# A change to a kernel

A Trainium2 kernel in raw Bass. Each change is traced through the code before it is run; then its result is given, and at the end why.

## The inputs

From the reference program:

~~~python
kernel_name = 'mk_xattn_ffn_d2_seqx_r4_cdb3c2'
~~~

The reference program's inputs, by name, type and shape:

~~~text
x: float32 [32, 128, 1024]
ctx_4096: float32 [32, 128, 1024]
L0_ffn_W_base: float32 [1024, 1024]
L0_ffn_b_base: float32 [1024]
L0_ffn_W_router: float32 [8, 1024]
L0_ffn_A_stack: float32 [8, 16, 1024]
L0_ffn_B_stack: float32 [8, 1024, 16]
L1_xattn_Wq: float32 [128, 128]
L1_xattn_bq: float32 [128]
L1_xattn_Wk: float32 [128, 128]
L1_xattn_bk: float32 [128]
L1_xattn_Wv: float32 [128, 128]
L1_xattn_bv: float32 [128]
L1_xattn_Wo: float32 [128, 128]
L1_xattn_bo: float32 [128]
L1_ffn_A: float32 [4, 16, 1024]
L1_ffn_B: float32 [4, 1024, 16]
L1_ffn_Wr: float32 [4, 1024]
~~~

## The kernel

This version passes the check below. Parts that the changes do not touch are left out, as marked.

~~~python
import math
from contextlib import ExitStack
import numpy as np
import concourse.bass as bass
from concourse import mybir
F32 = mybir.dt.float32
I32 = mybir.dt.int32
F16 = mybir.dt.float16
BF16 = mybir.dt.bfloat16
ALU = mybir.AluOpType
ACT = mybir.ActivationFunctionType
AX_X = mybir.AxisListType.X
P = 128
# ... lines 14 to 23 left out
        self.sem = sem
        self.per = per
    def after(self, b, k=None):
        return b * self.per + (self.per if k is None else k)
def spectral_tables():
# ... lines 29 to 33 left out
    odd = 2.0 * np.pi * np.outer(t, k + 0.5) / n
# ... lines 35 to 70 left out
def first(b):
    return isinstance(b, int) and b == 0
# ... lines 73 to 77 left out
def build(nc, x, ctx_in, spectra, identity, band, parity, base_w, base_b, ra0, b0, wqkvo, biases,
          ra1, b1, out):
    BATCH, _, D = x.shape
    KT = D // P
    HALF = D // 2
    E0, E1 = 8, 4
    RANK = 16
    SCALE0, SCALE1 = 32.0 / RANK, 16.0 / math.sqrt(16.0)
    HEADS, WINDOW = 8, 16
    HD = P // HEADS
    QB = 16
    NBLK = D // QB
    KEYS = 2 * QB
    PAD = WINDOW // 2
    NG = 4
    GB = NBLK // NG
    GW = GB * QB
# ... lines 95 to 98 left out
    with ctx:
        def sb(name, shape, dt=F32):
            return ctx.enter_context(nc.sbuf_tensor(name, shape, dt))
        small = sb("small", [P, 256])
        small_used = []
        def little(*shape):
            at, size = sum(small_used), math.prod(shape)
# ... lines 106 to 109 left out
        def signal(name, per=1):
            return Signal(ctx.enter_context(nc.semaphore(name)), per)
        tab = sb("tab", [P, 12, P])
        ident = sb("ident", [P, P])
# ... lines 114 to 116 left out
        par = sb("par", [P, 2])
        w_base_h = sb("w_base_h", [P, KT, D], F16)
        w_base_l = sb("w_base_l", [P, KT, D], F16)
        bias_base = sb("bias_base", [P, D])
        w_ra0_h = sb("w_ra0_h", [P, KT, E0 + P], F16)
        w_ra0_l = sb("w_ra0_l", [P, KT, E0 + P], F16)
        w_b0 = sb("w_b0", [P, D])
        w_att = sb("w_att", [P, 4, P])
        bias_att = sb("bias_att", [P, 4])
        w_ra1 = sb("w_ra1", [P, KT, E1 + E1 * RANK])
        w_b1 = sb("w_b1", [E1 * RANK, D])
        x_a = sb("x_a", [P, D])
        x_res = sb("x_res", [P, D])
        ctx_a = sb("ctx_a", [P, D])
        xn_a = sb("xn_a", [P, D])
        wt = xn_a
        q_spec = sb("q_spec", [P, D])
        w_odd = q_spec
        v_b = sb("v_b", [P, D])
        v_c = sb("v_c", [P, D])
        rest = sb("rest", [P, KT, P])
# ... lines 138 to 144 stand in the diff
        neg_max = sb("neg_max", [P, KT])
        psum_w = sb("psum_w", [P, KT])
        rec_w = sb("rec_w", [P, KT])
        x_b = sb("x_b", [P, D])
        ctx_b = sb("ctx_b", [P, D])
        xn_b = sb("xn_b", [P, D])
        even_words = sb("even_words", [P, D])
        xt_h = even_words[:, :].bitcast(F16)[:, 0:D]
        xt_l = even_words[:, :].bitcast(F16)[:, D:2 * D]
        k_h = sb("k_h", [P, D + 2 * PAD], F16)
        k_l = sb("k_l", [P, D + 2 * PAD], F16)
        v_pad = sb("v_pad", [P, D + 2 * PAD])
        q_diag = sb("q_diag", [P, NBLK, P])
        v_diag = sb("v_diag", [P, NBLK, 2, P // 2])
        x_c = sb("x_c", [P, D])
# ... lines 160 to 173 stand in the diff
        lg_mark = [little(16) for n in range(2)]
        lg_neg = [little(1) for n in range(2)]
        lg_exp = [little(E0) for n in range(2)]
        gate = [little(E0) for n in range(2)]
        gate_sum = [little(1) for n in range(2)]
        gate_rec = [little(1) for n in range(2)]
        mid = [sb(f"mid{n}", [P, [P, E1 * RANK][n]]) for n in range(2)]
        mid_t = [sb(f"mid_t{n}", [[P, E1 * RANK][n], P]) for n in range(2)]
# ... lines 182 to 188 left out
        idle_pool = little(1)
# ... lines 190 to 195 left out
        pc = psum("pc", 2)
        pa_lo, pa_hi = flat(pa[:, 0:2, :]), flat(pa[:, 2:4, :])
        pb_all, pc_all = flat(pb[:, :, :]), flat(pc[:, :, :])
        MID_AT = 256
        tab_in = signal("tab_in")
# ... lines 201 to 203 left out
        diag_set = signal("diag_set")
# ... lines 205 to 210 left out
        out_done = signal("out_done", 16)
# ... lines 212 to 215 left out
        mm_vb = signal("mm_vb")
        mm_vc = signal("mm_vc")
        mm_q = signal("mm_q")
# ... lines 219 to 225 stand in the diff
        negmax_out = signal("negmax_out", 2)
        ninth_found = signal("ninth_found")
        ninth_gone = signal("ninth_gone", KT)
        exp_out = signal("exp_out", KT)
        prob_masked = signal("prob_masked", KT)
        rec_out = signal("rec_out")
        prob_out = signal("prob_out")
# ... lines 233 to 243 left out
        tr_x = [signal(f"tr_x{n}", 2) for n in range(2)]
# ... lines 245 to 255 left out
        x2_moved = signal("x2_moved")
        x4_out = signal("x4_out")
# ... lines 258 to 261 left out
        kl_out = signal("kl_out")
        vh_out = signal("vh_out")
        vl_out = signal("vl_out")
# ... lines 265 to 272 stand in the diff
        sc_exp = signal("sc_exp", NG)
        sum_out = signal("sum_out", NG)
        srec_out = signal("srec_out", NG)
        p_out = signal("p_out", NG)
        ph_out = signal("ph_out", NG)
        pl_out = signal("pl_out", NG)
        pt_out = signal("pt_out", NG)
        mm_av = signal("mm_av", NG)
        av_out = signal("av_out", 2 * NG)
        mm_o = signal("mm_o")
        x3_out = signal("x3_out")
        tables = [(tab, spectra), (ident, identity), (band_mask, band), (par, parity)]
        consts = [(w_b0, b0), (w_att, wqkvo), (bias_att, biases), (w_ra1, ra1), (w_b1, b1)]
        TABLES_IN = 16 * len(tables)
# ... lines 287 to 289 left out
        base_f32 = v_diag[:, :, :, :].rearrange("p n a c -> p (n a c)")
        ra0_f32 = q_diag[:, :, :].rearrange("p n c -> p (n c)")[:, 0:KT * (E0 + P)]
# ... lines 292 to 296 left out
        def _(sp):
            def load_x(b):
                if not first(b):
                    sp.wait_ge(ln_out[0].sem, ln_out[0].after(b - 1))
                sp.dma_start(x_a[:, :], x[b]).then_inc(x_in.sem, 16)
            def load_x_res(b):
                if not first(b):
                    sp.wait_ge(x1_out.sem, x1_out.after(b - 1))
                sp.dma_start(x_res[:, :], x[b]).then_inc(xres_in.sem, 16)
            def load_ctx_a(b):
                if not first(b):
                    sp.wait_ge(mm_co.sem, mm_co.after(b - 1))
                sp.dma_start(ctx_a[:, :], ctx_in[b]).then_inc(ctxa_in.sem, 16)
            def load_ctx_b(b):
                if not first(b):
                    sp.wait_ge(mm_v.sem, mm_v.after(b - 1))
# ... lines 313 to 319 stand in the diff
            for place, source in tables[1:]:
                sp.dma_start(place[:], source).then_inc(tab_in.sem, 16)
            sp.dma_start(base_f32, base_w.rearrange("p k n -> p (k n)")).then_inc(w_in.sem, 16)
            sp.dma_start(ra0_f32, ra0.rearrange("p k n -> p (k n)")).then_inc(w_in.sem, 16)
            for place, source in consts:
                sp.dma_start(place[:], source).then_inc(const_in.sem, 16)
            sp.dma_start(bias_base[:, :], base_b.partition_broadcast(P)).then_inc(const_in.sem, 16)
# ... lines 327 to 329 left out
            def step(i, do_a, do_x, do_c):
                if do_a:
                    load_ctx_a(i + 1)
                if do_x:
                    load_x(i + 2)
                if not first(i):
                    load_ctx_b(i)
                if do_c:
                    store(i - 2)
                if do_a:
                    load_x_res(i + 1)
            step(0, True, True, False)
            step(1, True, True, False)
            with sp.Fori(2, BATCH - 2) as i:
                step(i, True, True, True)
            step(BATCH - 2, True, False, True)
            step(BATCH - 1, False, False, True)
            store(BATCH - 2)
            store(BATCH - 1)
            sp.wait_ge(out_done.sem, out_done.after(BATCH - 1))
        @block.tensor
        def _(pe):
            mm = nc.tensor.matmul
            def project(place, n, moving, lhsT):
                for h in range(2):
                    last = mm(place[:, n + h, :], lhsT, moving[:, h * HALF:(h + 1) * HALF],
                              start=True, stop=True)
                return last
            def a_context(b):
                pe.wait_ge(ctxa_in.sem, ctxa_in.after(b))
                if not first(b):
                    pe.wait_ge(prod_o.sem, prod_o.after(b - 1))
                project(pa, 0, ctx_a, tab[:, FWD_B, :]).then_inc(mm_vb.sem, 1)
                if not first(b):
                    pe.wait_ge(x1_out.sem, x1_out.after(b - 1))
                project(pa, 2, ctx_a, tab[:, FWD_C, :]).then_inc(mm_vc.sem, 1)
            def a_query(b):
                pe.wait_ge(vb_out.sem, vb_out.after(b))
                pe.wait_ge(ln_out[0].sem, ln_out[0].after(b))
# ... lines 369 to 374 stand in the diff
                    mm(place, c1[:, j * P:(j + 1) * P], tab[:, CORR_1, :], start=True, stop=False)
                    last = mm(place, c2[:, j * P:(j + 1) * P], tab[:, CORR_2, :], start=False, stop=True)
                    if j % 4 == 3:
                        last.then_inc(mm_corr.sem, 1)
            def a_weights(b):
                pe.wait_ge(prob_out.sem, prob_out.after(b))
                pe.wait_ge(vc_out.sem, vc_out.after(b))
                for j in range(KT):
                    place = pa[:, 2 + j // 4, (j % 4) * P:(j % 4 + 1) * P]
                    last = nc.tensor.transpose(place, prob[:, j, :], ident[:, :])
# ... lines 385 to 388 left out
                project(pa, 2, wt, tab[:, ODD_A, :]).then_inc(mm_wo.sem, 1)
                project(pa, 0, wt, tab[:, FWD_A, :]).then_inc(mm_we.sem, 1)
            def a_odd(b):
                pe.wait_ge(wo_out.sem, wo_out.after(b))
                project(pa, 2, ctx_a, tab[:, ODD_B, :]).then_inc(mm_bo.sem, 1)
                pe.wait_ge(prod_e.sem, prod_e.after(b))
                project(pa, 0, ctx_a, tab[:, ODD_C, :]).then_inc(mm_co.sem, 1)
# ... lines 396 to 404 left out
            def rows_to_features(b, n, ln, source, place):
                pe.wait_ge(ln_out[ln].sem, ln_out[ln].after(b))
                if n == 0:
                    if not first(b):
                        pe.wait_ge(ql_out.sem, ql_out.after(b - 1))
                else:
                    pe.wait_ge(x3_out.sem, x3_out.after(b))
                for j in range(KT):
                    last = nc.tensor.transpose(place[:, j // 4, (j % 4) * P:(j % 4 + 1) * P],
                                               source[:, j * P:(j + 1) * P], ident[:, :])
                    if j % 4 == 3:
                        last.then_inc(tr_x[n].sem, 1)
# ... lines 417 to 426 left out
            def b_base(b, h):
                if h == 0:
                    pe.wait_ge(midt_out[0].sem, midt_out[0].after(b))
                for j in range(KT):
                    cols = slice(j * P, (j + 1) * P)
                    for m, (rows, weights) in enumerate(((xt_h, w_base_h), (xt_h, w_base_l), (xt_l, w_base_h))):
                        mm(pb[:, h, :], rows[:, cols], weights[:, j, h * HALF:(h + 1) * HALF],
# ... lines 434 to 439 left out
            def b_mid(b):
                pe.wait_ge(mid_out[0].sem, mid_out[0].after(b))
                nc.tensor.transpose(pb[:, 0, MID_AT:MID_AT + P], mid[0][:, :], ident[:, :])\
                    .then_inc(tr_mid[0].sem, 1)
            def b_keys(b):
                pe.wait_ge(ctxb_in.sem, ctxb_in.after(b))
                pe.wait_ge(x2_out.sem, x2_out.after(b))
                project(pb, 0, ctx_b, w_att[:, 1, :]).then_inc(mm_k.sem, 1)
            def b_values(b):
                pe.wait_ge(kl_out.sem, kl_out.after(b))
                project(pb, 0, ctx_b, w_att[:, 2, :]).then_inc(mm_v.sem, 1)
            def b_queries(b):
                pe.wait_ge(ln_out[2].sem, ln_out[2].after(b))
                pe.wait_ge(vl_out.sem, vl_out.after(b))
                project(pb, 0, xn_b, w_att[:, 0, :]).then_inc(mm_qq.sem, 1)
            q_halves = words(q_diag[:, :, :])
# ... lines 456 to 461 stand in the diff
                    pe.wait_ge(sc_in.sem, sc_in.after(b, g))
                mm(pc[:, 0, :], ident_bf[:, :], band_bf[:, :].unsqueeze(1).to_broadcast([P, GB, KEYS]),
                   start=True, stop=False)
                for i in range(GB):
                    blk = g * GB + i
                    place = pc[:, 0, i * KEYS:(i + 1) * KEYS]
                    keys = slice(blk * QB, blk * QB + KEYS)
                    mm(place, q_halves[:, blk, :, HI], k_h[:, keys], start=False, stop=False)
                    mm(place, q_halves[:, blk, :, HI], k_l[:, keys], start=False, stop=False)
                    last = mm(place, q_halves[:, blk, :, LO], k_h[:, keys], start=False, stop=(i == GB - 1))
                last.then_inc(mm_sc.sem, 1)
            p_halves = words(sc_t[:, :, :, :])
            v_halves = words(v_diag[:, :, :, :].rearrange("p n a c -> p n (a c)"))
            def c_attend(b, g):
# ... lines 476 to 481 stand in the diff
                    pe.wait_ge(av_out.sem, av_out.after(b, 2 * g))
                for i in range(GB):
                    blk = g * GB + i
                    place = pc[:, 1, i * KEYS:(i + 1) * KEYS]
                    for m, (v_part, p_part) in enumerate(((HI, HI), (HI, LO), (LO, HI))):
                        last = mm(place, v_halves[:, blk, :, v_part], p_halves[:, g % 2, i, :, p_part],
                                  start=(m == 0), stop=(m == 2))
                last.then_inc(mm_av.sem, 1)
# ... lines 490 to 496 stand in the diff
                    last = mm(pc[:, 0, 0:E1 + E1 * RANK], xt_c[:, j * P:(j + 1) * P], w_ra1[:, j, :],
                              start=(j == 0), stop=(j == KT - 1))
                last.then_inc(mm_ra[1].sem, 1)
            def c_mid(b):
                pe.wait_ge(mid_out[1].sem, mid_out[1].after(b))
                nc.tensor.transpose(pc[:, 0, 384:384 + P], ident[:, :], ident[:, :])
                nc.tensor.transpose(pc[0:E1 * RANK, 0, MID_AT:MID_AT + P], mid[1][:, :], ident[:, :])\
                    .then_inc(tr_mid[1].sem, 1)
            def c_delta(b):
                pe.wait_ge(midt_out[1].sem, midt_out[1].after(b))
                for h in range(2):
                    last = mm(pc[:, h, :], mid_t[1][:, :], w_b1[:, h * HALF:(h + 1) * HALF],
                              start=True, stop=True)
                last.then_inc(mm_ffn[1].sem, 1)
            def step(i, do_a, do_b, do_c):
                b, c = i - 1, i - 2
                if do_c:
                    c_scores(c, 0)
                if do_a:
                    a_context(i)
                if do_b:
                    rows_to_features(b, 0, 1, xn_b, pb)
                if do_a:
# ... lines 520 to 560 left out
            pe.wait_ge(tab_in.sem, TABLES_IN)
# ... lines 562 to 572 left out
        def _(act):
            def copy(dst, src):
                return nc.scalar.activation(dst, src, ACT.Copy)
            def a_values(b, n):
                if n == 0:
                    act.wait_ge(mm_vb.sem, mm_vb.after(b))
                    if not first(b):
                        act.wait_ge(mm_agg.sem, mm_agg.after(b - 1))
                    copy(v_b[:, :], pa_lo).then_inc(vb_out.sem, 1)
                else:
                    act.wait_ge(mm_vc.sem, mm_vc.after(b))
                    copy(v_c[:, :], pa_hi).then_inc(vc_out.sem, 1)
            def a_query(b):
                act.wait_ge(mm_q.sem, mm_q.after(b))
                copy(q_spec[:, :], pa_lo).then_inc(q_out.sem, 1)
            def a_exp(b):
                for j in range(KT):
                    if j % 4 == 0:
                        act.wait_ge(negmax_out.sem, negmax_out.after(b, j // 4 + 1))
                    nc.scalar.activation(prob[:, j, :], pa[:, j // 4, (j % 4) * P:(j % 4 + 1) * P], ACT.Exp,
                                         bias=neg_max[:, j:j + 1]).then_inc(exp_out.sem, 1)
            def a_weights(b):
                for h in range(2):
                    act.wait_ge(tr_w.sem, tr_w.after(b, h + 1))
                    copy(wt[:, h * HALF:(h + 1) * HALF], pa[:, 2 + h, :]).then_inc(wt_out.sem, 1)
# ... lines 598 to 603 stand in the diff
            def b_keys(b):
                act.wait_ge(mm_k.sem, mm_k.after(b))
                if not first(b):
                    act.wait_ge(mm_sc.sem, mm_sc.after(b - 1))
                nc.scalar.activation(k_h[:, PAD:PAD + D], pb_all, ACT.Identity, bias=bias_att[:, 1:2])\
                    .then_inc(kh_out.sem, 1)
            v_halves = words(v_pad[:, :])
            def b_values(b):
                act.wait_ge(mm_v.sem, mm_v.after(b))
                nc.scalar.activation(v_halves[:, PAD:PAD + D, HI], pb_all, ACT.Identity,
                                     bias=bias_att[:, 2:3]).then_inc(vh_out.sem, 1)
            def b_value_blocks(b, odd):
                act.wait_ge(vt_out.sem, vt_out.after(b, odd + 1))
                if odd == 0:
# ... lines 618 to 624 stand in the diff
                    copy(place, v_t[odd][rows, :].rearrange("p (m a d) -> p m a d", a=2, d=HD))\
                        .then_inc(vd_out.sem, 1)
            def b_queries(b):
                act.wait_ge(mm_qq.sem, mm_qq.after(b))
                if not first(b):
                    act.wait_ge(pl_out.sem, pl_out.after(b - 1))
                nc.scalar.activation(words(q_hl)[:, :, HI], pb_all, ACT.Identity, bias=bias_att[:, 0:1])\
                    .then_inc(qh_out.sem, 1)
            def b_query_blocks(b, pair):
                if pair == 0:
                    act.wait_ge(ql_out.sem, ql_out.after(b))
                    act.wait_ge(diag_set.sem, 2)
                    if not first(b):
                        act.wait_ge(mm_sc.sem, mm_sc.after(b - 1))
                rows = slice(32 * pair, 32 * pair + 32)
                source = q_hl[rows, :].rearrange("p (n t) -> p n t", t=QB)
                for a in range(2):
                    col = (2 * pair + a) * QB
                    nc.scalar.activation(q_diag[rows, :, col:col + QB], source, ACT.Copy,
                                         scale=par[rows, a:a + 1]).then_inc(qd_out.sem, 1)
            def experts_exp(b, n, experts):
                act.wait_ge(gt[n].sem, gt[n].after(b, 5))
                nc.scalar.activation(lg_exp[n][:, 0:experts], lg[n][:, 0:experts], ACT.Exp,
                                     bias=lg_neg[n][:, :]).then_inc(gt_exp[n].sem, 1)
            def experts_mid(b, n, source, rows):
                act.wait_ge(tr_mid[n].sem, tr_mid[n].after(b))
                copy(mid_t[n][:, :], source[0:rows, 0, MID_AT:MID_AT + P]).then_inc(midt_out[n].sem, 1)
# ... lines 652 to 655 left out
            def c_high(b, g):
                act.wait_ge(p_out.sem, p_out.after(b, g + 1))
                copy(words(p_hl[:, g % 2, :, :])[:, :, :, HI], sc[:, g % 2, :, :]).then_inc(ph_out.sem, 1)
            def c_attended(b, g):
                act.wait_ge(mm_av.sem, mm_av.after(b, g + 1))
                if g == 0 and not first(b):
# ... lines 662 to 668 stand in the diff
                for h in range(2):
                    act.wait_ge(tr_x[1].sem, tr_x[1].after(b, h + 1))
                    copy(xt_c[:, h * HALF:(h + 1) * HALF], pc[:, h, :]).then_inc(xt_out[1].sem, 1)
            def step(i, do_a, do_b, do_c):
                b, c = i - 1, i - 2
                if do_a:
                    a_values(i, 0)
                if do_c:
                    c_exp(c, 0)
                if do_a:
                    a_values(i, 1)
                if do_b:
                    b_features(b)
                if do_a:
                    a_query(i)
                if do_c:
                    c_exp(c, 1)
                    c_high(c, 0)
                if do_b:
                    experts_exp(b, 0, E0)
                if do_c:
                    c_high(c, 1)
                if do_a:
                    a_exp(i)
                if do_c:
                    c_attended(c, 0)
                if do_b:
                    experts_mid(b, 0, pb, P)
                if do_c:
# ... lines 698 to 701 left out
                if do_a:
                    a_weights(i)
                if do_c:
                    c_attended(c, 2)
                    c_high(c, 3)
                if do_b:
                    b_keys(b)
                if do_c:
# ... lines 710 to 730 stand in the diff
            act.wait_ge(w_in.sem, 32)
            for part, whole in ((w_base_h, base_f32), (w_ra0_h, ra0_f32)):
                nc.scalar.activation(part[:, :, :].rearrange("p k n -> p (k n)"), whole, ACT.Copy,
                                     scale=W_SCALE).then_inc(w_hi.sem, 1)
            act.wait_ge(const_in.sem, CONSTS_IN)
            step(1, True, True, False)
            step(2, True, True, True)
            with act.Fori(3, BATCH) as i:
                step(i, True, True, True)
            step(BATCH, False, True, True)
            step(BATCH + 1, False, False, True)
        @block.vector
        def _(dve):
            v = nc.vector
            def layer_norm(b, n, rows, place):
                for h in range(2):
                    v.bn_stats(bn[n][:, h, :], rows[:, h * HALF:(h + 1) * HALF]).then_inc(ln_bn[n].sem, 1)
                dve_wait(dve, ln_bn[n], ln_bn[n].after(b))
                v.bn_aggr(mv[n][:, :], bn[n][:, :, :]).then_inc(ln_mv[n].sem, 1)
                var, t, u, y, steps = rs_v[n], rs_t[n], rs_u[n], rs_y[n], ln_rs[n]
                dve.wait_ge(ln_mv[n].sem, ln_mv[n].after(b))
                v.tensor_scalar(var[:, :], mv[n][:, 1:2], 1e-5, None, ALU.add).then_inc(steps.sem, 1)
                dve.wait_ge(steps.sem, steps.after(b, 1))
                v.tensor_scalar(y[:, :].bitcast(I32), var[:, :].bitcast(I32), -0.5, float(RSQRT_MAGIC),
                                ALU.mult, ALU.add).then_inc(steps.sem, 1)
                for k in range(RSQRT_ROUNDS):
                    at_step = 2 + 4 * k
                    dve.wait_ge(steps.sem, steps.after(b, at_step))
                    v.scalar_tensor_tensor(out=t[:, :], in0=y[:, :], scalar=y[:, :], in1=var[:, :],
                                           op0=ALU.mult, op1=ALU.mult).then_inc(steps.sem, 1)
                    dve.wait_ge(steps.sem, steps.after(b, at_step + 1))
                    v.tensor_scalar(u[:, :], t[:, :], 0.375, -1.25, ALU.mult, ALU.add).then_inc(steps.sem, 1)
                    dve.wait_ge(steps.sem, steps.after(b, at_step + 2))
                    v.tensor_scalar(u[:, :], u[:, :], t[:, :], 1.875, ALU.mult, ALU.add)\
                        .then_inc(steps.sem, 1)
                    dve.wait_ge(steps.sem, steps.after(b, at_step + 3))
                    v.tensor_tensor(y[:, :], y[:, :], u[:, :], ALU.mult).then_inc(steps.sem, 1)
                dve.wait_ge(steps.sem, steps.after(b))
                v.tensor_scalar(place[:, :], rows[:, :], mv[n][:, 0:1], y[:, :],
                                ALU.subtract, ALU.mult).then_inc(ln_out[n].sem, 1)
            def a_norm(b):
                dve.wait_ge(x_in.sem, x_in.after(b))
                if not first(b):
                    dve.wait_ge(mm_we.sem, mm_we.after(b - 1))
# ... lines 775 to 782 stand in the diff
                    dve_wait(dve, mm_corr, mm_corr.after(b, h + 1))
                    for j in range(4 * h, 4 * h + 4):
                        v.max(top8[:, j, :], pa[:, h, (j % 4) * P:(j % 4 + 1) * P]).then_inc(top_found.sem, 1)
# ... lines 786 to 790 left out
                    v.tensor_scalar(neg_max[:, 4 * h:4 * h + 4], top8[:, 4 * h:4 * h + 4, 0], -1.0, None,
                                    ALU.mult).then_inc(negmax_out.sem, 1)
            def a_ninth(b):
                v.tensor_reduce(ninth[:, :, 0], rest[:, :, :], AX_X, ALU.max).then_inc(ninth_found.sem, 1)
                dve_wait(dve, ninth_found, ninth_found.after(b))
                for j in range(KT):
                    v.match_replace(rest[:, j, :], ninth[:, j, :], rest[:, j, :], GONE)\
                        .then_inc(ninth_gone.sem, 1)
            def a_softmax(b):
                dve.wait_ge(exp_out.sem, exp_out.after(b))
                for j in range(KT):
                    dve.wait_ge(ninth_gone.sem, ninth_gone.after(b, j + 1))
                    v.scalar_tensor_tensor(out=prob[:, j, :], in0=rest[:, j, :], scalar=GONE_MAX,
                                           in1=prob[:, j, :], op0=ALU.is_le, op1=ALU.mult,
# ... lines 805 to 814 stand in the diff
                v.tensor_tensor(p2[:, :], pa_lo, v_c[:, :], ALU.mult).then_inc(prod_e.sem, 1)
            def a_products_odd(b):
                dve.wait_ge(mm_bo.sem, mm_bo.after(b))
                dve.wait_ge(wo_out.sem, wo_out.after(b))
                v.tensor_tensor(p3, pa_hi, w_odd[:, :], ALU.mult).then_inc(prod_o.sem, 1)
                dve.wait_ge(mm_co.sem, mm_co.after(b))
                v.tensor_tensor(p4, pa_lo, w_odd[:, :], ALU.mult).then_inc(prod_o.sem, 1)
            def a_residual(b):
                dve.wait_ge(mm_agg.sem, mm_agg.after(b))
                dve.wait_ge(xres_in.sem, xres_in.after(b))
                if not first(b):
                    dve.wait_ge(x2_moved.sem, x2_moved.after(b - 1))
                v.tensor_tensor(x_b[:, :], pa_hi, x_res[:, :], ALU.add).then_inc(x1_out.sem, 1)
            def b_norm(b, n, before):
                dve.wait_ge(before.sem, before.after(b))
                if n == 1:
                    if not first(b):
                        dve.wait_ge(mm_qq.sem, mm_qq.after(b - 1))
                else:
                    dve.wait_ge(tr_x[0].sem, tr_x[0].after(b))
                layer_norm(b, n, x_b, xn_b)
            def b_features(b):
                for h in range(2):
                    cols = slice(h * HALF, (h + 1) * HALF)
# ... lines 839 to 841 left out
            def b_base(b):
                dve.wait_ge(mm_ffn[0].sem, mm_ffn[0].after(b))
                dve.wait_ge(bias_added.sem, bias_added.after(b))
                v.scalar_tensor_tensor(out=x_b[:, :], in0=pb_all, scalar=1.0 / W_SCALE, in1=x_b[:, :],
                                       op0=ALU.mult, op1=ALU.add).then_inc(x2_out.sem, 1)
            v_halves = words(v_pad[:, :])
            def low_half(place, column, high, signal):
                v.scalar_tensor_tensor(out=place, in0=pb_all, scalar=bias_att[:, column:column + 1], in1=high,
                                       op0=ALU.add, op1=ALU.subtract).then_inc(signal.sem, 1)
# ... lines 851 to 861 stand in the diff
                dve.wait_ge(qh_out.sem, qh_out.after(b))
                low_half(words(q_hl)[:, :, LO], 0, words(q_hl)[:, :, HI], ql_out)
            def gates(b, n, source, experts, scale):
                g = gt[n]
                width = experts * RANK
                logit_scale = [1.0 / W_SCALE, 1.0][n]
                dve.wait_ge(mm_ra[n].sem, mm_ra[n].after(b))
                v.tensor_scalar(lg[n][:, 0:experts], source[:, 0, 0:experts], logit_scale, None, ALU.mult)\
# ... lines 870 to 876 left out
                v.tensor_scalar(lg_neg[n][:, :], lg_top[n][:, 0:1], -1.0, None, ALU.mult).then_inc(g.sem, 1)
                dve.wait_ge(g.sem, g.after(b, 5))
                dve.wait_ge(gt_exp[n].sem, gt_exp[n].after(b))
                v.scalar_tensor_tensor(out=gate[n][:, 0:experts], in0=lg_mark[n][:, 0:experts],
                                       scalar=TAKEN_MIN, in1=lg_exp[n][:, 0:experts], op0=ALU.is_ge,
                                       op1=ALU.mult, accum_out=gate_sum[n][:, :]).then_inc(g.sem, 1)
# ... lines 883 to 885 left out
                v.tensor_scalar(gate[n][:, 0:experts], gate[n][:, 0:experts], gate_rec[n][:, :], scale,
                                ALU.mult, ALU.mult).then_inc(g.sem, 1)
                dve.wait_ge(g.sem, g.after(b, 8))
                v.tensor_tensor(mid[n][:, :].rearrange("p (e r) -> p e r", r=RANK),
                                source[:, 0, experts:experts + width].rearrange("p (e r) -> p e r", r=RANK),
                                gate[n][:, 0:experts].unsqueeze(2).to_broadcast([P, experts, RANK]),
                                ALU.mult).then_inc(mid_out[n].sem, 1)
            def c_scores(b, g):
                source = pc[:, 0, :].rearrange("p (n k) -> p n k", k=KEYS)
                blocks = slice(g * GB, (g + 1) * GB)
                dve.wait_ge(mm_sc.sem, mm_sc.after(b, g + 1))
                v.tensor_reduce(sc_max[:, blocks], source, AX_X, ALU.max).then_inc(max_out.sem, 1)
                dve.wait_ge(max_out.sem, max_out.after(b, g + 1))
                v.tensor_tensor(sc[:, g % 2, :, :], source,
                                sc_max[:, blocks].unsqueeze(2).to_broadcast([P, GB, KEYS]),
                                ALU.subtract).then_inc(sc_in.sem, 1)
            def c_sums(b, g):
                blocks = slice(g * GB, (g + 1) * GB)
                dve.wait_ge(sc_exp.sem, sc_exp.after(b, g + 1))
                v.tensor_reduce(sc_sum[:, blocks], sc[:, g % 2, :, :], AX_X, ALU.add).then_inc(sum_out.sem, 1)
                dve.wait_ge(sum_out.sem, sum_out.after(b, g + 1))
                v.reciprocal(sc_rec[:, blocks], sc_sum[:, blocks]).then_inc(srec_out.sem, 1)
            def c_transpose(b, g):
# ... lines 909 to 913 left out
                if g >= 2:
                    dve.wait_ge(mm_av.sem, mm_av.after(b, g - 1))
                v.transpose(sc_t[:, g % 2, :, :].rearrange("p n k -> p (n k)"),
                            p_hl[:, g % 2, :, :].rearrange("p n k -> p (n k)")).then_inc(pt_out.sem, 1)
# ... lines 918 to 931 stand in the diff
                    b_norm(b, 1, x1_out)
                if do_c:
                    c_scores(c, 0)
                if do_b:
                    b_features(b)
                if do_c:
                    c_sums(c, 0)
                if do_a:
                    a_products(i)
                if do_c:
                    c_scores(c, 1)
                    c_transpose(c, 0)
                if do_b:
                    gates(b, 0, pb, E0, SCALE0)
                if do_c:
                    c_sums(c, 1)
                if do_a:
                    a_top(i)
                if do_c:
                    c_scores(c, 2)
                    c_transpose(c, 1)
                if do_a:
                    a_ninth(i)
                if do_c:
                    c_sums(c, 2)
                if do_a:
                    a_softmax(i)
                if do_c:
                    c_scores(c, 3)
                    c_transpose(c, 2)
                if do_b:
                    b_base(b)
                if do_c:
                    c_sums(c, 3)
                if do_b:
                    b_norm(b, 2, x2_out)
                if do_c:
                    c_transpose(c, 3)
                if do_b:
                    b_keys(b)
                if do_a:
                    a_products_even(i)
                if do_c:
                    c_attention_residual(c)
                if do_next:
# ... lines 977 to 988 stand in the diff
                if do_a:
                    a_residual(i)
            v.memset(ninth[:, :, :], GONE).then_inc(const_set.sem, 1)
# ... lines 992 to 998 left out
            dve.wait_ge(tab_in.sem, TABLES_IN)
            v.tensor_copy(ident_bf[:, :], ident[:, :])
# ... lines 1001 to 1003 left out
            step(0, True, False, False, True)
            for n, (part, high, whole) in enumerate(((w_base_l, w_base_h, base_f32), (w_ra0_l, w_ra0_h, ra0_f32))):
                dve.wait_ge(w_hi.sem, n + 1)
                v.scalar_tensor_tensor(out=part[:, :, :].rearrange("p k n -> p (k n)"), in0=whole,
                                       scalar=W_SCALE, in1=high[:, :, :].rearrange("p k n -> p (k n)"),
                                       op0=ALU.mult, op1=ALU.subtract).then_inc(w_lo.sem, 1)
            dve.wait_ge(const_in.sem, CONSTS_IN)
            step(1, True, True, False, True)
            step(2, True, True, True, True)
            with dve.Fori(3, BATCH - 1) as i:
                step(i, True, True, True, True)
            step(BATCH - 1, True, True, True, False)
            step(BATCH, False, True, True, False)
            step(BATCH + 1, False, False, True, False)
        @block.gpsimd
        def _(pool):
# ... lines 1020 to 1056 stand in the diff
    from concourse.bass_utils import run_bass_kernel_spmd as run
    f = {k: np.asarray(v) for k, v in inputs.items()}
    def tiles(w):
        return w.T.reshape(8, 128, -1).transpose(1, 0, 2)
    head_order = [2 * pair + a for a in range(2) for pair in range(4)]
# ... lines 1062 to 1064 left out
    data = {
        "x": f["x"],
        "ctx_in": f["ctx_4096"],
        "spectra": spectral_tables(),
        "identity": np.eye(128, dtype=np.float32),
        "band": np.where((key >= 0) & (key < 16), 0.0, GONE).astype(np.float32),
# ... lines 1071 to 1092 left out
~~~

## The check

Each version is built for the chip and then run in the instruction-level simulator with its race detector on. The run must end, and the outputs must be finite and agree with the reference within bounds. A version can fail by a data race, a semaphore race, a deadlock, NaN or inf, wrong values, a read of memory that it has not written, or a refusal by the build. The simulator fills memory that was never written with NaN and refuses most reads of bytes that still belong to an earlier tile.

## Change 1, to the kernel above

~~~diff
--- before.py
+++ after.py
@@ -138,7 +138,7 @@
         rest_flat = rest[:, :, :].rearrange("p a b -> p (a b)")
         prob = sb("prob", [P, KT, P])
         prob_flat = prob[:, :, :].rearrange("p a b -> p (a b)")
-        c1, c2 = q_spec, rest_flat
+        c1, c2 = xn_a, rest_flat
         p1, p2, p3, p4 = v_b, v_c, rest_flat, prob_flat
         top8 = sb("top8", [P, KT, 8])
         ninth = sb("ninth", [P, KT, 8])
@@ -160,14 +160,14 @@
         sc = sb("sc", [P, 2, GB, KEYS])
         p_hl = sb("p_hl", [P, 2, GB, KEYS])
         sc_t = sb("sc_t", [P, 2, GB, KEYS])
-        xn_c = sb("xn_c", [P, D])
+        rows_c = sb("rows_c", [P, D])
         sc_max = sb("sc_max", [P, NBLK])
         sc_sum = sb("sc_sum", [P, NBLK])
         sc_rec = sb("sc_rec", [P, NBLK])
         q_hl = sc[:, :, :, :].rearrange("p a n k -> p (a n k)")
         v_t = [even_words[:, :], p_hl[:, :, :, :].rearrange("p a n k -> p (a n k)")]
         xt_c = sc_t[:, :, :, :].rearrange("p a n k -> p (a n k)")
-        at = xn_c
+        xn_c = v_t[1]
         lg = [little(16) for n in range(2)]
         lg_top = [little(8) for n in range(2)]
         lg_pick = [little(8) for n in range(2)]
@@ -219,7 +219,8 @@
         vb_out = signal("vb_out")
         vc_out = signal("vc_out")
         q_out = signal("q_out")
-        prod_q = signal("prod_q", 2)
+        prod_q = signal("prod_q")
+        prod_q2 = signal("prod_q2")
         mm_corr = signal("mm_corr", 2)
         top_found = signal("top_found", KT)
         top_gone = signal("top_gone", KT)
@@ -265,8 +266,12 @@
         qh_out = signal("qh_out")
         ql_out = signal("ql_out")
         vt_out = signal("vt_out", 2)
-        vd_out = signal("vd_out", 8)
-        qd_out = signal("qd_out", HEADS)
+        PAIRS = HEADS // 2
+        POOL_PAIR = PAIRS - 1
+        vd_out = signal("vd_out", 2 * (PAIRS - 1))
+        vd_pool = signal("vd_pool", 2)
+        qd_out = signal("qd_out", 2 * (PAIRS - 1))
+        qd_pool = signal("qd_pool", 2)
         mm_sc = signal("mm_sc", NG)
         max_out = signal("max_out", NG)
         sc_in = signal("sc_in", NG)
@@ -313,7 +318,7 @@
                 sp.dma_start(ctx_b[:, :], ctx_in[b]).then_inc(ctxb_in.sem, 16)
             def store(b):
                 sp.wait_ge(x4_out.sem, x4_out.after(b))
-                sp.dma_start(out[b], xn_c[:, :]).then_inc(out_done.sem, 16)
+                sp.dma_start(out[b], rows_c[:, :]).then_inc(out_done.sem, 16)
             load_ctx_a(0)
             sp.dma_start(tab[:], spectra).then_inc(tab_in.sem, 16)
             load_x(0)
@@ -369,6 +374,7 @@
                 project(pa, 0, xn_a, tab[:, FWD_A, :]).then_inc(mm_q.sem, 1)
             def a_corr(b):
                 pe.wait_ge(prod_q.sem, prod_q.after(b))
+                pe.wait_ge(prod_q2.sem, prod_q2.after(b))
                 pe.wait_ge(q_out.sem, q_out.after(b))
                 for j in range(KT):
                     place = pa[:, j // 4, (j % 4) * P:(j % 4 + 1) * P]
@@ -456,6 +462,7 @@
             def c_scores(b, g):
                 if g == 0:
                     pe.wait_ge(qd_out.sem, qd_out.after(b))
+                    pe.wait_ge(qd_pool.sem, qd_pool.after(b))
                     if not first(b):
                         pe.wait_ge(x4_out.sem, x4_out.after(b - 1))
                 else:
@@ -476,6 +483,7 @@
                 pe.wait_ge(pt_out.sem, pt_out.after(b, g + 1))
                 if g == 0:
                     pe.wait_ge(vd_out.sem, vd_out.after(b))
+                    pe.wait_ge(vd_pool.sem, vd_pool.after(b))
                     if not first(b):
                         pe.wait_ge(x4_out.sem, x4_out.after(b - 1))
                 else:
@@ -490,7 +498,7 @@
             def c_output(b):
                 pe.wait_ge(av_out.sem, av_out.after(b))
                 pe.wait_ge(sc_in.sem, sc_in.after(b))
-                project(pc, 0, at, w_att[:, 3, :]).then_inc(mm_o.sem, 1)
+                project(pc, 0, rows_c, w_att[:, 3, :]).then_inc(mm_o.sem, 1)
             def c_router(b):
                 pe.wait_ge(xt_out[1].sem, xt_out[1].after(b))
                 for j in range(KT):
@@ -598,6 +606,9 @@
                 act.wait_ge(mm_wo.sem, mm_wo.after(b))
                 copy(w_odd[:, :], pa_hi).then_inc(wo_out.sem, 1)
             def b_features(b):
+                if not first(b):
+                    act.wait_ge(vd_out.sem, vd_out.after(b - 1))
+                    act.wait_ge(vd_pool.sem, vd_pool.after(b - 1))
                 for h in range(2):
                     act.wait_ge(tr_x[0].sem, tr_x[0].after(b, h + 1))
                     copy(xt_h[:, h * HALF:(h + 1) * HALF], pb[:, h, :]).then_inc(xt_out[0].sem, 1)
@@ -618,7 +629,7 @@
                     act.wait_ge(diag_set.sem, 2)
                     if not first(b):
                         act.wait_ge(mm_av.sem, mm_av.after(b - 1))
-                for pair in range(4):
+                for pair in range(POOL_PAIR):
                     rows = slice(32 * pair, 32 * pair + 32)
                     place = v_diag[rows, :, :, pair * HD:(pair + 1) * HD]\
                         .rearrange("p (m o) a d -> p o m a d", o=2)[:, odd]
@@ -662,7 +673,7 @@
                     act.wait_ge(out_done.sem, out_done.after(b - 1))
                 for a in range(2):
                     rows = slice(64 * a, 64 * a + 64)
-                    copy(at[rows, g * GW:(g + 1) * GW].rearrange("p (n t) -> p n t", t=QB),
+                    copy(rows_c[rows, g * GW:(g + 1) * GW].rearrange("p (n t) -> p n t", t=QB),
                          pc[rows, 1, :].rearrange("p (n s) -> p n s", s=KEYS)[:, :, a * QB:(a + 1) * QB])\
                         .then_inc(av_out.sem, 1)
             def c_features(b):
@@ -710,21 +721,21 @@
                     c_attended(c, 3)
                 if do_b:
                     b_values(b)
+                    b_queries(b)
+                if do_c:
+                    c_features(c)
+                if do_b:
+                    b_query_blocks(b, 0)
+                    b_query_blocks(b, 1)
+                if do_c:
+                    experts_exp(c, 1, E1)
+                if do_b:
+                    b_query_blocks(b, 2)
+                if do_c:
+                    experts_mid(c, 1, pc, E1 * RANK)
+                if do_b:
                     b_value_blocks(b, 0)
-                    b_queries(b)
-                if do_c:
-                    c_features(c)
-                if do_b:
                     b_value_blocks(b, 1)
-                if do_c:
-                    experts_exp(c, 1, E1)
-                if do_b:
-                    b_query_blocks(b, 0)
-                if do_c:
-                    experts_mid(c, 1, pc, E1 * RANK)
-                if do_b:
-                    for pair in range(1, 4):
-                        b_query_blocks(b, pair)
             act.wait_ge(tab_in.sem, TABLES_IN)
             act.wait_ge(const_set.sem, CONSTS_SET)
             step(0, True, False, False)
@@ -775,8 +786,6 @@
                 layer_norm(b, 0, x_a, xn_a)
             def a_products(b):
                 dve.wait_ge(q_out.sem, q_out.after(b))
-                dve.wait_ge(vc_out.sem, vc_out.after(b))
-                v.tensor_tensor(c2, q_spec[:, :], v_c[:, :], ALU.mult).then_inc(prod_q.sem, 1)
                 v.tensor_tensor(c1[:, :], q_spec[:, :], v_b[:, :], ALU.mult).then_inc(prod_q.sem, 1)
             def a_top(b):
                 for h in range(2):
@@ -805,10 +814,6 @@
                                            accum_out=psum_w[:, j:j + 1]).then_inc(prob_masked.sem, 1)
                 dve.wait_ge(prob_masked.sem, prob_masked.after(b))
                 v.reciprocal(rec_w[:, :], psum_w[:, :]).then_inc(rec_out.sem, 1)
-                dve.wait_ge(rec_out.sem, rec_out.after(b))
-                v.tensor_tensor(prob[:, :, :], prob[:, :, :],
-                                rec_w[:, :].unsqueeze(2).to_broadcast([P, KT, P]), ALU.mult)\
-                    .then_inc(prob_out.sem, 1)
             def a_products_even(b):
                 dve.wait_ge(mm_we.sem, mm_we.after(b))
                 v.tensor_tensor(p1[:, :], pa_lo, v_b[:, :], ALU.mult).then_inc(prod_e.sem, 1)
@@ -851,11 +856,14 @@
             def b_keys(b):
                 dve.wait_ge(kh_out.sem, kh_out.after(b))
                 low_half(k_l[:, PAD:PAD + D], 1, k_h[:, PAD:PAD + D], kl_out)
-            def b_values(b):
+            def b_values_low(b):
                 dve.wait_ge(vh_out.sem, vh_out.after(b))
                 low_half(v_halves[:, PAD:PAD + D, LO], 2, v_halves[:, PAD:PAD + D, HI], vl_out)
+            def b_values(b):
                 dve.wait_ge(vl_out.sem, vl_out.after(b))
                 dve.wait_ge(mm_ffn[0].sem, mm_ffn[0].after(b))
+                if not first(b):
+                    dve.wait_ge(tr_x[1].sem, tr_x[1].after(b - 1))
                 for odd in range(2):
                     v.transpose(v_t[odd], v_pad[:, odd * QB:odd * QB + D]).then_inc(vt_out.sem, 1)
             def b_queries(b):
@@ -918,14 +926,14 @@
             def c_attention_residual(b):
                 dve.wait_ge(mm_o.sem, mm_o.after(b))
                 dve.wait_ge(x2_moved.sem, x2_moved.after(b))
-                v.scalar_tensor_tensor(out=x_c[:, :], in0=pc_all, scalar=bias_att[:, 3:4], in1=x_c[:, :],
+                v.scalar_tensor_tensor(out=rows_c[:, :], in0=pc_all, scalar=bias_att[:, 3:4], in1=x_c[:, :],
                                        op0=ALU.add, op1=ALU.add).then_inc(x3_out.sem, 1)
             def c_norm(b):
                 dve.wait_ge(x3_out.sem, x3_out.after(b))
-                layer_norm(b, 3, x_c, xn_c)
+                layer_norm(b, 3, rows_c, xn_c)
             def c_result(b):
                 dve.wait_ge(mm_ffn[1].sem, mm_ffn[1].after(b))
-                v.tensor_tensor(xn_c[:, :], pc_all, x_c[:, :], ALU.add).then_inc(x4_out.sem, 1)
+                v.tensor_tensor(rows_c[:, :], pc_all, rows_c[:, :], ALU.add).then_inc(x4_out.sem, 1)
             def step(i, do_a, do_b, do_c, do_next):
                 b, c = i - 1, i - 2
                 if do_b:
@@ -977,12 +985,12 @@
                     a_norm(i + 1)
                 if do_a:
                     a_products_odd(i)
-                if do_b:
+                if do_c:
+                    c_norm(c)
+                if do_b:
+                    b_values_low(b)
+                    b_queries(b)
                     b_values(b)
-                if do_c:
-                    c_norm(c)
-                if do_b:
-                    b_queries(b)
                 if do_c:
                     gates(c, 1, pc, E1, SCALE1)
                     c_result(c)
@@ -1020,37 +1028,91 @@
             g_ = nc.gpsimd
             def b_bias(b):
                 pool.wait_ge(ln_out[1].sem, ln_out[1].after(b))
+                if not first(b):
+                    pool.wait_ge(vd_pool.sem, vd_pool.after(b - 1))
                 g_.tensor_tensor(x_b[:, :], x_b[:, :], bias_base[:, :], ALU.add).then_inc(bias_added.sem, 1)
             def b_move(b):
                 pool.wait_ge(x2_out.sem, x2_out.after(b))
                 if not first(b):
-                    pool.wait_ge(x4_out.sem, x4_out.after(b - 1))
-                g_.tensor_tensor(idle_pool[:, :], ident[:, 0:1], ident[:, 0:1], ALU.add)
+                    pool.wait_ge(x3_out.sem, x3_out.after(b - 1))
+                idle(slice(0, P))
                 g_.tensor_copy(x_c[:, :], x_b[:, :]).then_inc(x2_moved.sem, 1)
+            def a_product(b):
+                pool.wait_ge(q_out.sem, q_out.after(b))
+                pool.wait_ge(vc_out.sem, vc_out.after(b))
+                g_.tensor_tensor(c2, q_spec[:, :], v_c[:, :], ALU.mult).then_inc(prod_q2.sem, 1)
+            def a_normalise(b):
+                pool.wait_ge(rec_out.sem, rec_out.after(b))
+                g_.tensor_tensor(prob[:, :, :], prob[:, :, :],
+                                 rec_w[:, :].unsqueeze(2).to_broadcast([P, KT, P]), ALU.mult)\
+                    .then_inc(prob_out.sem, 1)
+            pool_rows = slice(32 * POOL_PAIR, 32 * POOL_PAIR + 32)
+            def b_value_blocks(b, odd):
+                pool.wait_ge(vt_out.sem, vt_out.after(b, odd + 1))
+                if odd == 0:
+                    if not first(b):
+                        pool.wait_ge(mm_av.sem, mm_av.after(b - 1))
+                else:
+                    pool.wait_ge(vd_pool.sem, vd_pool.after(b, odd))
+                idle(pool_rows)
+                place = v_diag[pool_rows, :, :, POOL_PAIR * HD:(POOL_PAIR + 1) * HD]\
+                    .rearrange("p (m o) a d -> p o m a d", o=2)[:, odd]
+                g_.tensor_copy(place, v_t[odd][pool_rows, :].rearrange("p (m a d) -> p m a d", a=2, d=HD))\
+                    .then_inc(vd_pool.sem, 1)
+            def b_query_blocks(b):
+                pool.wait_ge(ql_out.sem, ql_out.after(b))
+                pool.wait_ge(x2_moved.sem, x2_moved.after(b))
+                if not first(b):
+                    pool.wait_ge(mm_sc.sem, mm_sc.after(b - 1))
+                for a in range(2):
+                    if a == 1:
+                        pool.wait_ge(qd_pool.sem, qd_pool.after(b, a))
+                    col = (2 * POOL_PAIR + a) * QB
+                    g_.tensor_tensor(q_diag[pool_rows, :, col:col + QB],
+                                     q_hl[pool_rows, :].rearrange("p (n t) -> p n t", t=QB),
+                                     par[pool_rows, a:a + 1].unsqueeze(2).to_broadcast([32, NBLK, QB]),
+                                     ALU.mult).then_inc(qd_pool.sem, 1)
+            def idle(rows):
+                g_.tensor_tensor(idle_pool[rows, :], ident[rows, 0:1], ident[rows, 0:1], ALU.add)
             def c_normalise(b, g):
                 blocks = slice(g * GB, (g + 1) * GB)
                 pool.wait_ge(srec_out.sem, srec_out.after(b, g + 1))
                 g_.tensor_tensor(sc[:, g % 2, :, :], sc[:, g % 2, :, :],
                                  sc_rec[:, blocks].unsqueeze(2).to_broadcast([P, GB, KEYS]), ALU.mult)\
                     .then_inc(p_out.sem, 1)
-            def step(i, do_b, do_c):
+            def step(i, do_a, do_b, do_c):
                 b, c = i - 1, i - 2
                 if do_b:
                     b_bias(b)
-                if do_c:
-                    for g in range(NG):
-                        c_normalise(c, g)
+                elif do_c:
+                    pool.wait_ge(vd_pool.sem, vd_pool.after(c))
+                if do_a:
+                    a_product(i)
+                if do_c:
+                    c_normalise(c, 0)
+                    c_normalise(c, 1)
+                    c_normalise(c, 2)
+                if do_a:
+                    a_normalise(i)
+                if do_c:
+                    c_normalise(c, 3)
                 if do_b:
                     b_move(b)
+                    b_query_blocks(b)
+                    b_value_blocks(b, 0)
+                    b_value_blocks(b, 1)
+            pool.wait_ge(tab_in.sem, TABLES_IN)
+            step(0, True, False, False)
             pool.wait_ge(w_lo.sem, WEIGHTS_SPLIT)
             g_.memset(v_diag[:, :, :, :], 0.0).then_inc(diag_set.sem, 1)
             g_.memset(q_diag[:, :, :], 0.0).then_inc(diag_set.sem, 1)
-            step(1, True, False)
-            step(2, True, True)
+            pool.wait_ge(diag_set.sem, 2)
+            step(1, True, True, False)
+            step(2, True, True, True)
             with pool.Fori(3, BATCH) as i:
-                step(i, True, True)
-            step(BATCH, True, True)
-            step(BATCH + 1, False, True)
+                step(i, True, True, True)
+            step(BATCH, False, True, True)
+            step(BATCH + 1, False, False, True)
 _OUTS = [((32, 128, 1024), "float32")]
 def kernel(**inputs):
     import concourse.bacc as bacc
~~~

### Trace

1. Hunks in order.
- c1 moves from q_spec to xn_a.
- xn_c becomes rows_c; the name xn_c becomes v_t[1] (p_hl); `at` goes.
- prod_q has per=1, and prod_q2 is added.
- vd_out and qd_out have per=6; vd_pool and qd_pool (per=2) are added.
- store reads rows_c. PE a_corr, c_scores and c_attend gain waits; c_output reads rows_c.
- ACT b_features gains two waits, the value blocks drop pair 3, c_attended writes rows_c, and the step is reordered.
- DVE loses the c2 product and the normalisation of prob; b_values splits and gains a tr_x[1] wait; c_* use rows_c; the step is reordered.
- Pool gains a_product, a_normalise, both block builders, idle and step(0).

2. Counts. ACT value blocks: three pairs times two parities is 6 = `2 * (PAIRS - 1)`. Query blocks: pairs 0, 1, 2 times two is 6. Pool gives 2 on vd_pool and 2 on qd_pool. prod_q has one DVE increment per batch, prod_q2 one Pool increment. Every signal keeps one incrementing engine. Pool's self-waits `after(b, 1)` sit between its own two increments. Counts agree.

3. c1 in xn_a. Does the write meet PE's read in a_query? DVE waits q_out, which ACT issues after mm_q, so that read is over. PE reads c1 after prod_q. ACT later writes wt (the same bytes) after tr_w, a PE transpose behind a_corr, and PE matmuls complete in order. a_norm(i+1) waits mm_we. v_b is ready: mm_q follows PE's wait on vb_out. Closed.

4. c2 on Pool in rest. The old p3 of i-1 is read for mm_agg(i-1). ACT waits mm_agg(i-1) before vb_out(i), and q_out(i) comes through PE after vb_out(i); Pool waits q_out and vc_out. v_c is next overwritten by p2 after mm_we, which lies behind `pe.wait_ge(prod_q2...)`. q_spec is next overwritten as w_odd after mm_wo, also behind it. The dropped DVE wait on vc_out: p2 still reads v_c, but mm_we lies behind PE's `vc_out` wait in a_weights. Covered.

5. a_normalise. rec_out follows DVE's wait on all eight prob_masked, so prob and rec_w are complete. PE waits prob_out before its transposes. p4 writes prob after mm_co, behind those transposes. The next reciprocal into rec_w is downstream of prob_out through PE. The broadcast operand has the form c_normalise already uses on Pool; all operands are SBUF.

6. rows_c. ACT c_attended(c,0) waits out_done(c-1); PE reads it for mm_o; DVE waits mm_o, then writes `out=rows_c`; layer_norm waits x3_out; c_result waits mm_ffn[1], which lies behind ln_out[3] through PE, then adds in place; the store waits x4_out. x_c is now read only by the x3 instruction, so Pool's `x3_out.after(b - 1)` is enough before b_move overwrites it.

7. xn_c in p_hl: GB=16, KEYS=32, so 2*16*32 = 1024 words, the needed width. Before c_norm(c) writes it, all p_hl users of c must end: pt_out leads to mm_av, av_out, mm_o, x3. After it, DVE's b_values(b) overwrites p_hl as v_t[1]; does it beat PE's transposes? `dve.wait_ge(tr_x[1].sem, tr_x[1].after(b - 1))` with b-1 = c closes it. At b=0 there is no c.

8. v_t against later writers. v_t[1](c) is overwritten by c_high(c,0). At i=2, b=1: ACT b_features waits vd_out(0)=6 and vd_pool(0)=2 before c_high. A middle trip i=10 waits for batch 8, the same c. Last step i=33: b_features is absent. Pool's `elif do_c` waits vd_pool(31), c_normalise gives p_out, and c_high waits that, so Pool's reads are ordered. ACT's own vd reads precede its own write through the same p_out: DVE's c_sums waits sc_exp, which ACT raises after those reads.

9. q_hl in sc. ACT writes HI after pl_out(b-1); DVE LO after qh_out; Pool and ACT read after ql_out. The next writer is DVE c_scores(b,0), after mm_sc, which PE issues after qd_out and qd_pool. q_diag overwrite: Pool waits mm_sc(b-1). The zeroing: `pool.wait_ge(diag_set.sem, 2)`. v_diag: Pool waits mm_av(b-1).

10. Pool shapes. q_diag rows 96:128, columns 96:112 and 112:128, giving [32,64,16]; q_hl splits into 64 by 16; par [32,1] becomes [32,1,1] and broadcasts. v_diag columns 48:64 after rearrange are [32,32,2,16]; the source is 32*2*16 = 1024. Multiplying by 0 or 1 could spoil packed words only if the fp32 word were inf or NaN. If the halves are fp16 a finite upper half has at most 0x7BFF, hence a finite fp32. A -0.0 result is harmless in a matmul. The definition of `words` is left out. Consecutive Pool instructions are not a barrier between Q7 cores, but every new one reads its own partitions.

11. Start. Pool step(0) now precedes the w_lo wait. Is that a cycle? It needs q_out(0), vc_out(0), rec_out(0), all from step 0 of ACT and DVE, which run ahead of the weight split; idle is not called in step 0 and is defined by then. No cycle.

12. Deadlock in a middle step. DVE: x3, c_norm, b_values_low (vh_out), b_queries (qh_out), b_values (tr_x[1](c)), gates(c). ACT: b_values, b_queries, c_features, query blocks 0 and 1, experts_exp, block 2, experts_mid, value blocks. qh_out needs mm_qq, which needs vl_out, now issued earlier on DVE and free of later DVE work. PE's order here is left out. Could PE meet c_router before b_queries? ACT had b_queries before c_features previously as well, so that order would already have stopped the earlier version. tr_x[1] needs ln_out[3] and x3_out, both earlier on DVE. gates needs xt_out[1], before any ACT wait on gates. experts_mid no longer waits behind value blocks.

13. Pool across steps. a_product(i) precedes c_normalise(c,0); q_out(i) precedes c_high(c,0) on ACT and does not need it. c_normalise(c,2) needs c_sums 2, before a_softmax on DVE; a_normalise needs rec_out; c_normalise(c,3) follows c_sums 3. DVE waits for mm_we only after c_transpose(c,3), and p_out 4 needs only rec_out first. b_move then needs x2_out and x3_out(c). x3(c) needs x2_moved(c), from the step before. a_residual needs x2_moved(b), issued ahead of Pool's block work. No circular wait.

14. Weighing. No fault was found. The riskiest access is xn_c sharing p_hl with v_t[1], closed by DVE's tr_x[1] wait. The remaining doubt is PE's unseen step order and unseen uses of the renamed buffers. Forecast: a pass.

Verdict before the run: it passes the check (chance of passing: 82 in 100).

### Result

The version passed the check.

## Why change 1 passed

A near version failed with a data race:

~~~text
RaceCondition: Serialization hazard (Pool instruction with Q7 core 6 reading SBUF partitions 96-111 then Pool instruction with Q7 core 0 reading SBUF partitions 96-111): the earlier instruction is Pool instruction #14 and engine Pool is only synchronized with Pool instructions through #12 when the current instruction issues; two Q7 cores both reading, or both writing, the same 16 SBUF partitions at the same time can corrupt data and hang the Pool engine (seen on trn2 hardware). Make the Pool engine wait for the earlier instruction's completion before it issues the current one.
Earlier instruction:
[cut]
~~~

From that version to this one (the hunks that bear on the fault; 2 others are left out):

~~~diff
--- before.py
+++ after.py
@@ -1026,4 +1029,6 @@
             def b_bias(b):
                 pool.wait_ge(ln_out[1].sem, ln_out[1].after(b))
+                if not first(b):
+                    pool.wait_ge(vd_pool.sem, vd_pool.after(b - 1))
                 g_.tensor_tensor(x_b[:, :], x_b[:, :], bias_base[:, :], ALU.add).then_inc(bias_added.sem, 1)
             def b_move(b):
@@ -1050,5 +1055,5 @@
                 else:
                     pool.wait_ge(vd_pool.sem, vd_pool.after(b, odd))
-                idle()
+                idle(pool_rows)
                 place = v_diag[pool_rows, :, :, POOL_PAIR * HD:(POOL_PAIR + 1) * HD]\
                     .rearrange("p (m o) a d -> p o m a d", o=2)[:, odd]
@@ -1057,4 +1062,5 @@
             def b_query_blocks(b):
                 pool.wait_ge(ql_out.sem, ql_out.after(b))
+                pool.wait_ge(x2_moved.sem, x2_moved.after(b))
                 if not first(b):
                     pool.wait_ge(mm_sc.sem, mm_sc.after(b - 1))
@@ -1067,6 +1073,6 @@
                                      par[pool_rows, a:a + 1].unsqueeze(2).to_broadcast([32, NBLK, QB]),
                                      ALU.mult).then_inc(qd_pool.sem, 1)
-            def idle():
-                g_.tensor_tensor(idle_pool[:, :], ident[:, 0:1], ident[:, 0:1], ALU.add)
+            def idle(rows):
+                g_.tensor_tensor(idle_pool[rows, :], ident[rows, 0:1], ident[rows, 0:1], ALU.add)
             def c_normalise(b, g):
                 blocks = slice(g * GB, (g + 1) * GB)
@@ -1079,4 +1085,6 @@
                 if do_b:
                     b_bias(b)
+                elif do_c:
+                    pool.wait_ge(vd_pool.sem, vd_pool.after(c))
                 if do_a:
                     a_product(i)
~~~

The risk is Pool switching between full-width instructions and ones starting at `pool_rows`, partition 96. Q7 cores count from the start partition, so partitions 96-111 are core 6's in the first kind and core 0's in the second. The message states the rule: Pool must wait for the earlier instruction before two cores read, or write, the same 16 partitions.

The near version ran `b_move`'s full-width copy into `b_query_blocks` with only `ql_out` and `mm_sc` waits. This is likely the reported pair; the message names core 6 then core 0, not the lines. A full-width `idle()` before the start-96 copy in `b_value_blocks` is a second such pair.

This version adds `pool.wait_ge(x2_moved.sem, x2_moved.after(b))` and `idle(pool_rows)`. For the switch back, `b_bias` waits on `vd_pool.after(b - 1)`, and the last step, which has no `b_bias`, uses the `elif do_c` wait on `vd_pool.after(c)`. Dropping either return wait alone is not run. Before change 1 every printed Pool instruction was full width, so no partition changed core.

On a chip. No chip run of this version is shown, and a pass in the simulator leaves that open.

The trace in hindsight. The forecast was right, but the deciding risk was never tested. Step 10 is false: "every new one reads its own partitions"; `pool_rows` starts at 96, so core 0 reads 96-111, which core 6 reads in full-width instructions. Step 8 used the `elif do_c` wait for `p_hl` only, missing its role between Pool cores. Step 12 guessed at PE's left-out order and step 10 at the left-out `words`; the pass settles both for the simulator. Step 12's "now issued earlier on DVE" does not hold against the old order: `vl_out` moves behind `c_norm(c)`, though it still precedes `b_queries`. Steps 3 to 9 close the buffer moves mostly from printed waits; left-out lines stand behind some of them, among others PE's aggregation in step 4, the low half of DVE's `b_features` in step 8 and the issue of `pl_out` in step 9.

To carry over. When work moved to Pool starts at a partition other than 0, check every neighbouring Pool instruction with a different start partition, in both directions and across steps, for a wait on the earlier one's completion.
